# A change to a kernel

A Trainium2 kernel in Tile for eight cores. Each change is traced through the code before it is run; then its result is given, and at the end why.

## The inputs

From the reference program:

~~~python
kernel_name = 'mk_macaron_d1_jaxref_r8_4e8ae1'
~~~

The reference program's inputs, by name, type and shape, before any split over the cores:

~~~text
L0_attn_x: bfloat16 [4, 512, 128]
L0_attn_in_proj_w: bfloat16 [512, 128]
L0_attn_conv_w: bfloat16 [256, 1, 4]
L0_attn_conv_b: bfloat16 [256]
L0_attn_x_proj_w: bfloat16 [40, 256]
L0_attn_dt_proj_w: bfloat16 [256, 8]
L0_attn_dt_proj_b: bfloat16 [256]
L0_attn_A_log: bfloat16 [256, 16]
L0_attn_D: bfloat16 [256]
L0_attn_out_proj_w: bfloat16 [128, 256]
L0_ffn_gate_w: bfloat16 [8, 128]
L0_ffn_w1: bfloat16 [8, 512, 128]
L0_ffn_w2: bfloat16 [8, 128, 512]
L0_ffn_w3: bfloat16 [8, 512, 128]
~~~

## The kernel

This version passes the check below.

~~~python
from itertools import zip_longest
from concourse import mybir
import concourse.bass as bass
F32 = mybir.dt.float32
BF = mybir.dt.bfloat16
I32 = mybir.dt.int32
U32 = mybir.dt.uint32
AF = mybir.ActivationFunctionType
OP = mybir.AluOpType
AX = mybir.AxisListType
ET = mybir.EngineType
ALL8 = [list(range(8))]
def input_shard_spec():
    return {
        "L0_attn_x": (("core_a", "core_b"), "hbm", None),
        "L0_attn_A_log": ("hbm", None),
        "L0_attn_dt_proj_w": ("hbm", None),
        "L0_attn_dt_proj_b": ("hbm",),
        "L0_attn_D": ("hbm",),
    }
def weave(*gens):
    for _ in zip_longest(*gens):
        pass
def run(gen):
    for _ in gen:
        pass
def kernel(tc, ins, outs):
    nc = tc.nc
    ins = {k: v[(slice(None),) * len(v.shape)] for k, v in ins.items()}
    with tc.sbuf_pool(name="w", bufs=1) as wp, tc.sbuf_pool(name="a", bufs=1) as ap, \
            tc.sbuf_pool(name="d", bufs=3) as dp, tc.psum_pool(name="ps", bufs=1) as ps:
        with tc.manual_schedule(engines={ET.PE, ET.Activation, ET.DVE, ET.SP}):
            body(tc, nc, ins, outs, wp, ap, dp, ps)
def body(tc, nc, ins, outs, wp, ap, dp, ps):
    V, S, G, T = nc.vector, nc.scalar, nc.gpsimd, nc.tensor
    def pbank(tag="h", bufs=4, dt=F32, shape=(128, 512)):
        return ps.tile(list(shape), dt, name="ps_" + tag, tag=tag, bufs=bufs)
    def mbank(dt=F32, shape=(128, 512)):
        return pbank(tag="m", bufs=1, dt=dt, shape=shape)
    def ybank(shape=(128, 512)):
        return pbank(tag="y", bufs=1, shape=shape)
    def abank(shape=(128, 512)):
        return pbank(tag="acc", bufs=2, shape=shape)
    pool_ops = []
    x_bf = ap.tile([128, 2, 128], BF, name="x_bf")
    gw = wp.tile([8, 128], BF, name="gw")
    w1T = wp.tile([128, 1, 4096], BF, name="w1T")
    w3T = wp.tile([128, 1, 4096], BF, name="w3T")
    w2T = wp.tile([128, 4, 1024], BF, name="w2T")
    w1f = ins["L0_ffn_w1"].rearrange("e f h -> (e f) h")
    w3f = ins["L0_ffn_w3"].rearrange("e f h -> (e f) h")
    w2f = ins["L0_ffn_w2"].rearrange("e h f -> (e h) f")
    alog = wp.tile([128, 16], BF, name="alog")
    ipn = wp.tile([128, 4, 128], BF, name="ipn")
    opn = wp.tile([128, 256], BF, name="opn")
    xpn = wp.tile([32, 256], BF, name="xpn")
    xp8 = wp.tile([8, 256], BF, name="xp8")
    dtw = wp.tile([128, 8], BF, name="dtw")
    cw = wp.tile([128, 2, 4], BF, name="cw")
    vec = wp.tile([128, 4], BF, name="vec")
    def ld1(dst, src, a, b):
        nc.sync.dma_start_transpose(out=dst[:, :, a * 512:b * 512], in_=src[a * 512:b * 512])
    def ld2(a, b):
        nc.sync.dma_start_transpose(out=w2T[:, :, a * 128:b * 128], in_=w2f[a * 128:b * 128])
    nc.sync.dma_start(out=x_bf[:], in_=ins["L0_attn_x"].rearrange("b (j p) c -> p (b j) c", p=128))
    nc.scalar.dma_start(out=gw[:], in_=ins["L0_ffn_gate_w"])
    nc.scalar.dma_start(out=alog[:], in_=ins["L0_attn_A_log"])
    ld1(w1T, w1f, 0, 2)
    ld1(w3T, w3f, 0, 2)
    nc.sync.dma_start(out=ipn[:], in_=ins["L0_attn_in_proj_w"].rearrange("(c p) h -> p c h", p=128))
    nc.sync.dma_start(out=cw[:], in_=ins["L0_attn_conv_w"].rearrange("(c p) o k -> p c (o k)", p=128))
    ld2(0, 2)
    ld1(w1T, w1f, 2, 5)
    ld1(w3T, w3f, 2, 5)
    nc.sync.dma_start(out=dtw[:], in_=ins["L0_attn_dt_proj_w"])
    nc.sync.dma_start(out=xpn[:], in_=ins["L0_attn_x_proj_w"][8:40])
    nc.sync.dma_start(out=xp8[:], in_=ins["L0_attn_x_proj_w"][0:8])
    ld1(w1T, w1f, 5, 8)
    ld2(2, 5)
    nc.sync.dma_start(out=opn[:], in_=ins["L0_attn_out_proj_w"])
    nc.sync.dma_start(out=vec[:, 0:2], in_=ins["L0_attn_conv_b"].rearrange("(c p) -> p c", p=128))
    ld1(w3T, w3f, 5, 8)
    nc.sync.dma_start(out=vec[:, 2:3], in_=ins["L0_attn_dt_proj_b"].rearrange("(p o) -> p o", o=1))
    nc.sync.dma_start(out=vec[:, 3:4], in_=ins["L0_attn_D"].rearrange("(p o) -> p o", o=1))
    ld2(5, 8)
    S.preload_act_table_set("natural_log_exp_and_others")
    eps_t = wp.tile([128, 1], F32, name="eps_t")
    V.memset(eps_t[:], 1e-5)
    ones = wp.tile([128, 1], BF, name="ones")
    V.memset(ones[:], 1.0)
    onesf = wp.tile([128, 1], F32, name="onesf")
    V.memset(onesf[:], 1.0)
    xin = ap.tile([128, 515], BF, name="xin")
    V.memset(xin[:, 0:3], 0.0)
    pid_v = V.partition_id()
    b2 = V.snap((pid_v // 2) * 2)
    half = V.snap(pid_v % 2)
    oth = V.snap(1 - half)
    vhs = (half, oth)
    idb = wp.tile([128, 128], BF, name="idb")
    idf = wp.tile([128, 128], F32, name="idf")
    G.affine_select(out=idf[:], in_=onesf[:].broadcast_to([128, 128]), compare_op=OP.is_equal, fill=0.0, base=0,
                    pattern=[[-1, 128]], channel_multiplier=1)
    V.tensor_copy(idb[:], idf[:])
    iota8 = wp.tile([128, 8], F32, name="iota8")
    G.iota(iota8[:], pattern=[[1, 8]], base=0, channel_multiplier=0, allow_small_or_imprecise_dtypes=True)
    def g_stats(xt, js, mv):
        st = dp.tile([128, 2, 6], F32, name="st", tag="st")
        for j in js:
            V.bn_stats(st[:, j, :], xt[:, j, :])
        yield
        for j in js:
            V.bn_aggr(mv[:, j, :], st[:, j, :])
        yield
    def g_rstd_dve(mv, r, js):
        jl = slice(js[0], js[-1] + 1)
        n = len(js)
        v = dp.tile([128, n, 1], F32, name="v", tag="v")
        V.tensor_scalar(v[:], mv[:, jl, 1:2], 1e-5, None, OP.add)
        yield
        yb = dp.tile([128, n, 1], I32, name="yb", tag="yb")
        V.tensor_scalar(yb[:], v[:].bitcast(I32), 1, None, OP.logical_shift_right)
        yield
        yi = dp.tile([128, n, 1], I32, name="yi", tag="yi")
        V.tensor_scalar(yi[:], yb[:], -1.0, 1597463007.0, OP.mult, OP.add)
        yield
        y = yi[:].bitcast(F32)
        for it in range(2):
            t1 = dp.tile([128, n, 1], F32, name="t1", tag="t1")
            V.scalar_tensor_tensor(t1[:], y, -0.5, y, OP.mult, OP.mult)
            yield
            t2 = dp.tile([128, n, 1], F32, name="t2", tag="t2")
            V.tensor_tensor(t2[:], t1[:], v[:], OP.mult)
            yield
            yn = r[:, jl, :] if it == 1 else dp.tile([128, n, 1], F32, name="yn", tag="yn")[:]
            V.scalar_tensor_tensor(yn, t2[:], 1.5, y, OP.add, OP.mult)
            y = yn
            yield
    def rstd_act(mv, r, js):
        jl = slice(js[0], js[-1] + 1)
        lv = dp.tile([128, len(js), 1], F32, name="lv", tag="lv")
        S.activation(lv[:], mv[:, jl, 1:2], AF.Ln, bias=eps_t[:])
        S.activation(r[:, jl, :], lv[:], AF.Exp, scale=-0.5)
    def apply_ln(out, xt, mv, r, j):
        V.tensor_scalar(out[:, j, :], xt[:, j, :], mv[:, j, 0:1], r[:, j, :], OP.subtract, OP.mult)
    class F:
        pass
    def ffn_state():
        f = F()
        f.mv = ap.tile([128, 2, 2], F32, name="mv", tag="mv", bufs=2)
        f.r = ap.tile([128, 2, 1], F32, name="r", tag="r", bufs=2)
        f.xn = ap.tile([128, 2, 128], F32, name="xn", tag="xn", bufs=2)
        f.xnT = ap.tile([128, 2, 128], BF, name="xnT", tag="xnT", bufs=2)
        f.xnTf = ap.tile([128, 2, 128], F32, name="xnTf", tag="xnTf", bufs=2)
        f.wt = ap.tile([128, 2, 8], F32, name="wt", tag="wt", bufs=2)
        return f
    def transp(f, js):
        jl = slice(js[0], js[-1] + 1)
        pt = mbank(shape=(128, len(js), 128))
        for k, j in enumerate(js):
            T.transpose(pt[:, k, :], f.xn[:, j, :], idf[:])
        S.copy(f.xnT[:, jl, :], pt[:])
        V.tensor_copy(f.xnTf[:, jl, :], pt[:])
    def g_gate(f, js):
        n = len(js)
        jl = slice(js[0], js[-1] + 1)
        sp = mbank(shape=(128, n, 8))
        for k, j in enumerate(js):
            T.matmul(sp[:, k, :], f.xnTf[:, j, :], gT[:], start=True, stop=True)
        def tl(name, shape, dt=F32):
            return dp.tile([128] + list(shape), dt, name=name, tag="g_" + name, bufs=2)
        s = tl("s", (n, 8))
        V.tensor_copy(s[:], sp[:])
        yield
        top = tl("top", (n, 8))
        idx = tl("idx", (n, 8), U32)
        for k in range(n):
            V.max(top[:, k, :], s[:, k, :])
        yield
        for k in range(n):
            V.max_index(idx[:, k, :], top[:, k, :], s[:, k, :])
        SH = [128, n, 2, 8]
        tk = top[:, :, 0:2].unsqueeze(3).broadcast_to(SH)
        d = tl("d", (n, 2, 8))
        V.tensor_tensor(d[:], tk, top[:].unsqueeze(2).broadcast_to(SH), OP.subtract)
        yield
        ab = tl("ab", (n, 8))
        V.scalar_tensor_tensor(ab[:], top[:], -1.0, top[:], OP.mult, OP.max)
        th = tl("th", (n, 2, 8))
        S.activation(th[:], d[:], AF.Tanh, scale=0.5)
        yield
        idxf = tl("idxf", (n, 2))
        V.tensor_copy(idxf[:], idx[:, :, 0:2])
        fac = tl("fac", (n, 2, 8))
        V.tensor_tensor(fac[:], tk, ab[:].unsqueeze(2).broadcast_to(SH), OP.max)
        yield
        oh = tl("oh", (n, 2, 8))
        V.tensor_tensor(oh[:], iota8[:].unsqueeze(1).unsqueeze(1).broadcast_to(SH),
                        idxf[:].unsqueeze(3).broadcast_to(SH), OP.is_equal)
        keep = tl("keep", (n, 2, 8))
        V.scalar_tensor_tensor(keep[:], fac[:], 0.02, d[:], OP.mult, OP.is_ge)
        yield
        den = tl("den", (n, 2, 8))
        V.tensor_scalar(den[:], th[:], 1.0, -0.5, OP.add, OP.mult)
        V.memset(keep[:, :, 1, 0:1], 0.0)
        yield
        V.reciprocal(den[:], den[:])
        num = tl("num", (n, 2, 8))
        V.scalar_tensor_tensor(num[:], th[:], 1.0, keep[:], OP.subtract, OP.mult)
        yield
        ee = tl("ee", (n, 2, 8))
        V.tensor_tensor(ee[:], num[:], den[:], OP.mult)
        yield
        ssum = tl("ssum", (n, 2))
        V.tensor_reduce(ssum[:], ee[:], AX.X, OP.add)
        yield
        V.reciprocal(ssum[:], ssum[:])
        yield
        wk = tl("wk", (n, 2, 8))
        V.tensor_tensor(wk[:], oh[:], ssum[:].unsqueeze(3).broadcast_to(SH), OP.mult)
        yield
        V.tensor_tensor(f.wt[:, jl, :], wk[:, :, 0, :], wk[:, :, 1, :], OP.add)
        yield
    def unit_h1(f, e, j):
        h1 = pbank()
        for c in range(4):
            T.matmul(h1[:, c * 128:(c + 1) * 128], w1T[:, 0, e * 512 + c * 128:e * 512 + (c + 1) * 128],
                     f.xnT[:, j, :], start=True, stop=True)
        s1 = ap.tile([128, 512], BF, name="s1", tag="s1", bufs=16)
        S.activation(s1[:], h1[:], AF.Silu)
        return s1
    def unit_h3(e, rhs, s1, on_pool):
        h3 = pbank()
        for c in range(4):
            T.matmul(h3[:, c * 128:(c + 1) * 128], w3T[:, 0, e * 512 + c * 128:e * 512 + (c + 1) * 128],
                     rhs, start=True, stop=True)
        hh = ap.tile([128, 512], BF, name="hh", tag="hh", bufs=8)
        if on_pool:
            t3 = dp.tile([128, 512], BF, name="t3", tag="t3")
            S.copy(t3[:], h3[:])
            pool_ops.append(G.tensor_tensor(hh[:], t3[:], s1[:], OP.mult))
        else:
            V.tensor_tensor(hh[:], h3[:], s1[:], OP.mult)
        return hh
    def unit_y(e, hh, y, start, stop):
        for c in range(4):
            T.matmul(y, hh[:, c * 128:(c + 1) * 128], w2T[:, c, e * 128:(e + 1) * 128],
                     start=start and c == 0, stop=stop and c == 3)
    def warm(src, n):
        wpst = ybank()
        for _ in range(n):
            T.matmul(wpst[:], idb[:], src, start=True, stop=True)
    idb4 = idb[:].unsqueeze(1).broadcast_to([128, 4, 128])
    f = ffn_state()
    run(g_stats(x_bf, (0, 1), f.mv))
    rstd_act(f.mv, f.r, (0, 1))
    An = wp.tile([128, 16], F32, name="An")
    S.activation(An[:], alog[:], AF.Exp)
    S.preload_act_table_set("silu_and_others")
    gps = mbank(dt=BF, shape=(128, 8))
    T.transpose(gps[:], gw[:], idb[:8, :8])
    warm(idb4, 5)
    gT = wp.tile([128, 8], F32, name="gT")
    V.tensor_copy(gT[:], gps[:])
    for j in range(2):
        apply_ln(f.xn, x_bf, f.mv, f.r, j)
    transp(f, (0, 1))
    warm(idb4, 1)
    Ab = wp.tile([128, 16], BF, name="Ab")
    V.tensor_scalar(Ab[:], An[:], -1.0, None, OP.mult)
    R = wp.tile([128, 16, 8, 16], BF, name="R")
    RA = wp.tile([128, 16, 8, 16], BF, name="RA")
    for dst, src in ((R, ones[:].unsqueeze(1).broadcast_to([128, 128, 16])),
                     (RA, Ab[:].unsqueeze(1).broadcast_to([128, 128, 16]))):
        G.affine_select(out=dst[:].rearrange("p i a s -> p (i a) s"), in_=src, compare_op=OP.is_equal, fill=0.0, base=0,
                        pattern=[[-1, 128], [0, 16]], channel_multiplier=1)
    E0 = wp.tile([128, 248], BF, name="E0")
    G.affine_select(out=E0[:], in_=ones[:].broadcast_to([128, 248]), compare_op=OP.is_ge, fill=0.0, base=16 * 120,
                    pattern=[[-16, 248]], channel_multiplier=1)
    last_g = G.affine_select(out=E0[:], in_=E0[:], compare_op=OP.is_ge, fill=0.0, base=15 - 16 * 120,
                             pattern=[[16, 248]], channel_multiplier=-1)
    vecf = wp.tile([128, 4], F32, name="vecf")
    cwo = wp.tile([128, 2, 4], F32, name="cwo")
    wcn = wp.tile([128, 2, 4, 128], BF, name="wcn")
    ipz = wp.tile([128, 1, 128], BF, name="ipz")
    wc = wp.tile([128, 2, 4, 128], BF, name="wc")
    wz = wp.tile([128, 128], BF, name="wz")
    opT = wp.tile([128, 2, 128], BF, name="opT")
    xpT = wp.tile([128, 2, 32], BF, name="xpT")
    wB = wp.tile([128, 2, 8, 16], BF, name="wB")
    wC = wp.tile([128, 2, 8, 16], BF, name="wC")
    dtwT = wp.tile([8, 128], BF, name="dtwT")
    wdt = wp.tile([128, 2, 128], BF, name="wdt")
    dD = wp.tile([128, 128], BF, name="dD")
    def g_prep1():
        V.tensor_copy(ipz[:], ipn[:, bass.ds(half + 2, 1), :])
        for c in range(2):
            V.tensor_copy(cwo[:, c:c + 1, :], cw[:, bass.ds(vhs[c], 1), :])
        yield
        for c in range(2):
            for k in range(4):
                V.tensor_scalar(wcn[:, c:c + 1, k, :], ipn[:, bass.ds(vhs[c], 1), :], cwo[:, c, k:k + 1], None, OP.mult)
                if k % 2:
                    yield
    def g_prep2():
        for c in range(2):
            tp = mbank(dt=BF)
            for k in range(4):
                T.transpose(tp[:, k * 128:(k + 1) * 128], wcn[:, c, k, :], idb[:])
            V.tensor_copy(wc[:, c].rearrange("p k f -> p (k f)"), tp[:])
            yield
        tp = mbank(dt=BF, shape=(128, 3, 128))
        T.transpose(tp[:, 0], ipz[:, 0, :], idb[:])
        V.tensor_copy(wz[:], tp[:, 0])
        yield
        tp = mbank(dt=BF, shape=(128, 2, 32))
        for c in range(2):
            T.transpose(tp[:, c], xpn[:, c * 128:(c + 1) * 128], idb[:32, :32])
        V.tensor_copy(xpT[:], tp[:])
        yield
        dps = mbank(dt=BF, shape=(8, 128))
        T.transpose(dps[:], dtw[:], idb[:])
        V.tensor_copy(dtwT[:], dps[:])
        yield
        for c in range(2):
            V.tensor_copy(wB[:, c], xpT[:, bass.ds(vhs[c], 1), 0:16].broadcast_to([128, 8, 16]))
            V.tensor_copy(wC[:, c], xpT[:, bass.ds(vhs[c], 1), 16:32].broadcast_to([128, 8, 16]))
        yield
        wps2 = mbank(shape=(128, 2, 128))
        for c in range(2):
            T.matmul(wps2[:, c, :], xp8[:, c * 128:(c + 1) * 128], dtwT[:], start=True, stop=True)
        for c in range(2):
            V.tensor_copy(wdt[:, c:c + 1, :], wps2[:, bass.ds(vhs[c], 1), :])
        yield
        tp = mbank(dt=BF, shape=(128, 2, 128))
        for c in range(2):
            T.transpose(tp[:, c], opn[:, c * 128:(c + 1) * 128], idb[:])
        V.tensor_copy(opT[:], tp[:])
        yield
        for c in range(2):
            V.tensor_copy(vecf[:, c:c + 1], vec[:, bass.ds(vhs[c], 1)])
        V.tensor_copy(vecf[:, 2:4], vec[:, 2:4])
        V.tensor_scalar(dD[:], idb[:], vecf[:, 3:4], None, OP.mult)
        yield
    def g_ffn(f, resid, out, units, pool_set, look, side_steps, fill=None):
        gg = g_gate(f, (0, 1))
        next(gg)
        def chain():
            if fill is not None:
                yield from fill
            yield from gg
        side = chain()
        s1, tick = {}, 0
        todo = []
        ybanks, ycount, ycols = {}, {}, {}
        accs, acnt = {}, {0: 0, 1: 0}
        state = {"side": True, "nb": 0}
        outq = []
        def step_side(n):
            for _ in range(n):
                if state["side"] and next(side, "end") == "end":
                    state["side"] = False
        def do_y(e, j, hh):
            key = (j, e // 4)
            if key not in ybanks:
                if state["nb"] >= 2:
                    step_side(100)
                    flush_scale()
                ybanks[key] = ybank((128, 4, 128)) if state["nb"] % 2 == 0 else mbank(shape=(128, 4, 128))
                state["nb"] += 1
            unit_y(e, hh, ybanks[key][:, e % 4], True, True)
            ycount[key] = ycount.get(key, 0) + 1
            if ycount[key] == 4:
                todo.append((tick + 1, "scale", key, lambda: do_scale(key)))
        def do_scale(key):
            j, q = key
            if state["side"]:
                todo.append((tick + 1, "scale", key, lambda: do_scale(key)))
                return
            sc = ap.tile([128, 4, 128], BF, name="sc", tag="sc", bufs=3)
            V.tensor_tensor(sc[:], ybanks[key][:], f.wt[:, j, 4 * q:4 * q + 4].unsqueeze(2).broadcast_to([128, 4, 128]), OP.mult)
            todo.append((tick + 2, "acc", key, lambda: do_acc(key, sc)))
        def do_acc(key, sc):
            j, q = key
            if j not in accs:
                accs[j] = abank((128, 128))
            for k in range(4):
                T.matmul(accs[j][:], idb[:], sc[:, k, :], start=acnt[j] == 0, stop=acnt[j] == 7)
                acnt[j] += 1
            if acnt[j] == 8:
                V.tensor_tensor(out[:, j, :], accs[j][:], resid[:, j, :], OP.add)
                outq.append(j)
        def flush_scale():
            for it in [i for i in todo if i[1] == "scale"]:
                todo.remove(it)
                it[3]()
        def service(force=False):
            for it in sorted([i for i in todo if force or i[0] <= tick], key=lambda i: i[0]):
                todo.remove(it)
                it[3]()
        for n in range(-look, len(units)):
            m = n + look
            if m < len(units):
                s1[units[m]] = unit_h1(f, *units[m])
            if n < 0:
                step_side(side_steps)
                continue
            tick += 1
            e, j = units[n]
            on_pool = n in pool_set
            hh = unit_h3(e, f.xnT[:, j, :], s1[e, j], on_pool)
            todo.append((tick + (4 if on_pool else 2), "y", (e, j), lambda e=e, j=j, hh=hh: do_y(e, j, hh)))
            service()
            step_side(side_steps)
            while outq:
                yield outq.pop(0)
        step_side(100)
        while todo:
            tick += 1
            service()
            while outq:
                yield outq.pop(0)
    x1 = ap.tile([128, 2, 128], F32, name="x1")
    grp = lambda a, b: [(e, j) for e in range(a, b) for j in range(2)]
    for q in g_ffn(f, x_bf, x1, grp(0, 8), (1, 4, 7, 10, 12), 3, 2, g_prep1()):
        pass
    tc.hold_ready_signals(ALL8, pool_ops[-1].ins)
    xn2 = ap.tile([128, 2, 128], BF, name="xn2")
    mine = ap.tile([128, 2, 128], BF, name="mine")
    every = ap.tile([128, 2, 8, 128], BF, name="every")
    def exchange(pairs, after):
        with tc.collective(replica_groups=ALL8, shared_outs=[d for d, _ in pairs], sems=len(pairs)) as cc:
            ns = []
            for q, (dst, src) in enumerate(pairs):
                ns.append(cc.remote_dma_broadcast_einops(dst, src, remote_sem=cc.sems[q], repeat="R p f -> S p R f"))
            for q, (dst, src) in enumerate(pairs):
                cc.wait_inc(cc.sems[q], ns[q], acquire=[dst])
                after(q)
    S.preload_act_table_set("natural_log_exp_and_others")
    mv2 = ap.tile([128, 2, 2], F32, name="mv", tag="mv", bufs=2)
    r2 = ap.tile([128, 2, 1], F32, name="r", tag="r", bufs=2)
    run(g_stats(x1, (0, 1), mv2))
    rstd_act(mv2, r2, (0, 1))
    S.preload_act_table_set("silu_and_others")
    pt2 = mbank(dt=BF, shape=(128, 2, 128))
    for j in range(2):
        apply_ln(xn2, x1, mv2, r2, j)
        T.transpose(pt2[:, j], xn2[:, j, :], idb[:])
    V.tensor_copy(mine[:], pt2[:])
    def put_xin(j):
        V.tensor_copy(xin[:, 3:515].rearrange("p (r j t) -> p r j t", r=2, j=2)[:, :, j, :],
                      every[:, j, bass.ds(b2, 2), :])
    run(g_prep2())
    warm(mine[:].rearrange("p j t -> p (j t)").unsqueeze(1).broadcast_to([128, 2, 256]), 4)
    exchange([(every[:, j], mine[:, j, :]) for j in range(2)], put_xin)
    u = ap.tile([128, 2, 512], BF, name="u")
    sz = ap.tile([128, 512], BF, name="sz")
    dt_ = ap.tile([128, 512], BF, name="dt_")
    dtu = ap.tile([128, 512], BF, name="dtu")
    Br = ap.tile([128, 512], BF, name="Br")
    Cr = ap.tile([128, 512], BF, name="Cr")
    yg = ap.tile([128, 2, 2, 128], BF, name="yg")
    zp = pbank()
    T.matmul(zp[:], wz[:], xin[:, 3:515], start=True, stop=True)
    S.activation(sz[:], zp[:], AF.Silu)
    for c in range(2):
        up = pbank()
        for k in range(4):
            T.matmul(up[:], wc[:, c, k, :], xin[:, k:k + 512], start=(k == 0), stop=(k == 3))
        S.activation(u[:, c, :], up[:], AF.Silu, bias=vecf[:, c:c + 1])
    dtp, bps, cps, yp = pbank(), pbank(), ybank(), abank()
    for c in range(2):
        for p_, w_ in ((dtp, wdt[:, c, :]), (bps, wB[:, c].rearrange("p a b -> p (a b)")),
                       (cps, wC[:, c].rearrange("p a b -> p (a b)"))):
            T.matmul(p_[:], w_, u[:, c, :], start=(c == 0), stop=(c == 1))
    S.activation(dt_[:], dtp[:], AF.Softplus, bias=vecf[:, 2:3])
    V.tensor_copy(Br[:], bps[:])
    V.tensor_tensor(dtu[:], dt_[:], u[:, 0, :], OP.mult)
    V.tensor_copy(Cr[:], cps[:])
    T.matmul(yp[:], dD[:], u[:, 0, :], start=True, stop=False)
    S.preload_act_table_set("natural_log_exp_and_others")
    with tc.manual_schedule(engines={ET.Pool}):
        dBs, hss, dAs = {}, {}, {}
        ON_POOL = (3, 6, 9)
        pend = []
        def hc(i):
            hC = dp.tile([128, 512], BF, name="hC", tag="hC", bufs=8)
            if i in ON_POOL:
                G.tensor_tensor(hC[:], hss[i][:], Cr[:], OP.mult)
                pend.append((i + 10, i, hC))
            else:
                V.tensor_tensor(hC[:], hss[i][:], Cr[:], OP.mult)
                pend.append((i + 6, i, hC))
        nmm = 0
        for i in range(24):
            if i < 16:
                p1 = pbank()
                T.matmul(p1[:], RA[:, i].rearrange("p a b -> p (a b)"), dt_[:], start=True, stop=True)
                warm(dt_[:], 1)
                p2 = pbank()
                T.matmul(p2[:], R[:, i].rearrange("p a b -> p (a b)"), dtu[:], start=True, stop=True)
                dA = dp.tile([128, 512], F32, name="dA", tag="dA", bufs=8)
                dAs[i] = dA
                dB = dp.tile([128, 512], BF, name="dB", tag="dB", bufs=8)
                dBs[i] = dB
                S.activation(dA[:], p1[:], AF.Exp)
                if i == 0:
                    V.tensor_tensor(dB[:], p2[:], Br[:], OP.mult)
                else:
                    dx = dp.tile([128, 512], BF, name="dx", tag="dx", bufs=6)
                    S.copy(dx[:], p2[:])
                    G.tensor_tensor(dB[:], dx[:], Br[:], OP.mult)
            if 1 <= i <= 16:
                hs = dp.tile([128, 512], BF, name="hs", tag="hs", bufs=8)
                V.tensor_tensor_scan(hs[:], dAs[i - 1][:], dBs[i - 1][:], 0.0, OP.mult, OP.add)
                hss[i - 1] = hs
            if i >= 2 and i - 2 < 16 and i - 2 not in ON_POOL:
                hc(i - 2)
            if i >= 6 and i - 6 in ON_POOL:
                hc(i - 6)
            for it in [q for q in pend if q[0] <= i]:
                pend.remove(it)
                nmm += 1
                T.matmul(yp[:], E0[:, 120 - 8 * it[1]:248 - 8 * it[1]], it[2][:], start=False, stop=(nmm == 16))
    assert nmm == 16
    for j in range(2):
        V.tensor_tensor(yg[:, j], yp[:].rearrange("p (r j t) -> p r j t", r=2, j=2)[:, :, j, :],
                        sz[:].rearrange("p (r j t) -> p r j t", r=2, j=2)[:, :, j, :], OP.mult)
    yall = ap.tile([128, 2, 8, 256], BF, name="yall")
    yo = ap.tile([128, 2, 2, 128], BF, name="yo")
    x2 = ap.tile([128, 2, 128], F32, name="x2")
    x3 = ap.tile([128, 2, 128], BF, name="x3")
    f = ffn_state()
    ygf = yg[:].rearrange("p j r t -> p (j r t)")
    warm(ygf, 5)
    def out_proj(j):
        V.tensor_copy(yo[:, j].unsqueeze(2), yall[:, j, bass.ds(b2, 2), :].rearrange("p c (r t) -> p c r t", r=2)[:, :, bass.ds(half, 1), :])
        op_ = pbank(shape=(128, 128))
        for c in range(2):
            T.matmul(op_[:], yo[:, j, c, :], opT[:, c, :], start=(c == 0), stop=(c == 1))
        V.tensor_tensor(x2[:, j, :], op_[:], x1[:, j, :], OP.add)
        run(g_stats(x2, (j,), f.mv))
        if j == 0:
            warm(ygf, 2)
    exchange([(yall[:, j], yg[:, j].rearrange("p r t -> p (r t)")) for j in range(2)], out_proj)
    warm(ygf, 4)
    rstd_act(f.mv, f.r, (0, 1))
    S.preload_act_table_set("silu_and_others")
    for j in range(2):
        apply_ln(f.xn, x2, f.mv, f.r, j)
    transp(f, (0, 1))
    warm(ygf, 1)
    fin = ap.tile([128, 2, 8, 128], BF, name="fin")
    ov = outs[0][:, :, :].rearrange("b (h j p) c -> j p (b h) c", j=2, h=2)
    col = lambda j, a, b: [(e, j) for e in range(a, b)]
    for j in g_ffn(f, x2, x3, col(0, 0, 8) + col(1, 0, 8), (1, 3, 6, 9, 12), 3, 2):
        def store(q):
            nc.sync.dma_start(out=ov[j], in_=fin[:, j])
        exchange([(fin[:, j], x3[:, j, :])], store)
~~~

## The check

Each version is built for the chip and then run in the instruction-level simulator with its race detector on. The run must end, and the outputs must be finite and agree with the reference within bounds. A version can fail by a data race, a semaphore race, a deadlock, NaN or inf, wrong values, a read of memory that it has not written, or a refusal by the build. The simulator fills memory that was never written with NaN and refuses most reads of bytes that still belong to an earlier tile. Tile gives a tile its slot at its first write; tiles of one tag take their slots in the order in which the code first writes them, while other ready work may be reordered; a deadlock over slots is found when the kernel is built.

## Change 1, to the kernel above

~~~diff
--- before.py
+++ after.py
@@ -42,6 +42,8 @@
     def abank(shape=(128, 512)):
         return pbank(tag="acc", bufs=2, shape=shape)
     pool_ops = []
+    def abank_bf(shape):
+        return pbank(tag="acc", bufs=2, dt=BF, shape=shape)
     x_bf = ap.tile([128, 2, 128], BF, name="x_bf")
     gw = wp.tile([8, 128], BF, name="gw")
     w1T = wp.tile([128, 1, 4096], BF, name="w1T")
@@ -303,52 +305,47 @@
                 if k % 2:
                     yield
     def g_prep2():
-        for c in range(2):
-            tp = mbank(dt=BF)
+        tp = abank_bf((128, 8, 128))
+        for c in range(2):
             for k in range(4):
-                T.transpose(tp[:, k * 128:(k + 1) * 128], wcn[:, c, k, :], idb[:])
-            V.tensor_copy(wc[:, c].rearrange("p k f -> p (k f)"), tp[:])
-            yield
-        tp = mbank(dt=BF, shape=(128, 3, 128))
-        T.transpose(tp[:, 0], ipz[:, 0, :], idb[:])
-        V.tensor_copy(wz[:], tp[:, 0])
-        yield
-        tp = mbank(dt=BF, shape=(128, 2, 32))
-        for c in range(2):
-            T.transpose(tp[:, c], xpn[:, c * 128:(c + 1) * 128], idb[:32, :32])
-        V.tensor_copy(xpT[:], tp[:])
-        yield
-        dps = mbank(dt=BF, shape=(8, 128))
-        T.transpose(dps[:], dtw[:], idb[:])
-        V.tensor_copy(dtwT[:], dps[:])
+                T.transpose(tp[:, c * 4 + k], wcn[:, c, k, :], idb[:])
+        V.tensor_copy(wc[:].rearrange("p c k f -> p (c k f)"), tp[:].rearrange("p a f -> p (a f)"))
+        yield
+        tp = abank_bf((128, 512))
+        T.transpose(tp[:, 0:128], ipz[:, 0, :], idb[:])
+        T.transpose(tp[:8, 128:256], dtw[:], idb[:])
+        for c in range(2):
+            T.transpose(tp[:, 256 + c * 32:288 + c * 32], xpn[:, c * 128:(c + 1) * 128], idb[:32, :32])
+        V.tensor_copy(wz[:], tp[:, 0:128])
+        V.tensor_copy(dtwT[:], tp[:8, 128:256])
+        yield
+        V.tensor_copy(xpT[:].rearrange("p c f -> p (c f)"), tp[:, 256:320])
+        wps2 = abank((128, 2, 128))
+        for c in range(2):
+            T.matmul(wps2[:, c, :], xp8[:, c * 128:(c + 1) * 128], dtwT[:], start=True, stop=True)
+        for c in range(2):
+            V.tensor_copy(wdt[:, c:c + 1, :], wps2[:, bass.ds(vhs[c], 1), :])
         yield
         for c in range(2):
             V.tensor_copy(wB[:, c], xpT[:, bass.ds(vhs[c], 1), 0:16].broadcast_to([128, 8, 16]))
             V.tensor_copy(wC[:, c], xpT[:, bass.ds(vhs[c], 1), 16:32].broadcast_to([128, 8, 16]))
         yield
-        wps2 = mbank(shape=(128, 2, 128))
-        for c in range(2):
-            T.matmul(wps2[:, c, :], xp8[:, c * 128:(c + 1) * 128], dtwT[:], start=True, stop=True)
-        for c in range(2):
-            V.tensor_copy(wdt[:, c:c + 1, :], wps2[:, bass.ds(vhs[c], 1), :])
-        yield
+    def prep3():
         tp = mbank(dt=BF, shape=(128, 2, 128))
         for c in range(2):
             T.transpose(tp[:, c], opn[:, c * 128:(c + 1) * 128], idb[:])
         V.tensor_copy(opT[:], tp[:])
-        yield
         for c in range(2):
             V.tensor_copy(vecf[:, c:c + 1], vec[:, bass.ds(vhs[c], 1)])
         V.tensor_copy(vecf[:, 2:4], vec[:, 2:4])
         V.tensor_scalar(dD[:], idb[:], vecf[:, 3:4], None, OP.mult)
-        yield
-    def g_ffn(f, resid, out, units, pool_set, look, side_steps, fill=None):
+    def g_ffn(f, resid, out, units, pool_set, look, side_steps, fill=((), ())):
         gg = g_gate(f, (0, 1))
         next(gg)
         def chain():
-            if fill is not None:
-                yield from fill
+            yield from fill[0]
             yield from gg
+            yield from fill[1]
         side = chain()
         s1, tick = {}, 0
         todo = []
@@ -396,8 +393,9 @@
                 it[3]()
         def service(force=False):
             for it in sorted([i for i in todo if force or i[0] <= tick], key=lambda i: i[0]):
-                todo.remove(it)
-                it[3]()
+                if it in todo:
+                    todo.remove(it)
+                    it[3]()
         for n in range(-look, len(units)):
             m = n + look
             if m < len(units):
@@ -409,7 +407,7 @@
             e, j = units[n]
             on_pool = n in pool_set
             hh = unit_h3(e, f.xnT[:, j, :], s1[e, j], on_pool)
-            todo.append((tick + (4 if on_pool else 2), "y", (e, j), lambda e=e, j=j, hh=hh: do_y(e, j, hh)))
+            todo.append((tick + (3 if on_pool else 2), "y", (e, j), lambda e=e, j=j, hh=hh: do_y(e, j, hh)))
             service()
             step_side(side_steps)
             while outq:
@@ -422,7 +420,9 @@
                 yield outq.pop(0)
     x1 = ap.tile([128, 2, 128], F32, name="x1")
     grp = lambda a, b: [(e, j) for e in range(a, b) for j in range(2)]
-    for q in g_ffn(f, x_bf, x1, grp(0, 8), (1, 4, 7, 10, 12), 3, 2, g_prep1()):
+    for q in g_ffn(f, x_bf, x1, [(0, 0), (1, 0), (0, 1), (1, 1), (2, 0), (3, 0), (2, 1), (3, 1),
+                                   (4, 0), (4, 1), (5, 0), (6, 0), (7, 0), (5, 1), (6, 1), (7, 1)],
+                   (1, 4, 6, 9, 11, 13), 3, 3, (g_prep1(), g_prep2())):
         pass
     tc.hold_ready_signals(ALL8, pool_ops[-1].ins)
     xn2 = ap.tile([128, 2, 128], BF, name="xn2")
@@ -436,6 +436,7 @@
             for q, (dst, src) in enumerate(pairs):
                 cc.wait_inc(cc.sems[q], ns[q], acquire=[dst])
                 after(q)
+    warm(idb4, 6)
     S.preload_act_table_set("natural_log_exp_and_others")
     mv2 = ap.tile([128, 2, 2], F32, name="mv", tag="mv", bufs=2)
     r2 = ap.tile([128, 2, 1], F32, name="r", tag="r", bufs=2)
@@ -450,8 +451,8 @@
     def put_xin(j):
         V.tensor_copy(xin[:, 3:515].rearrange("p (r j t) -> p r j t", r=2, j=2)[:, :, j, :],
                       every[:, j, bass.ds(b2, 2), :])
-    run(g_prep2())
-    warm(mine[:].rearrange("p j t -> p (j t)").unsqueeze(1).broadcast_to([128, 2, 256]), 4)
+    prep3()
+    warm(mine[:].rearrange("p j t -> p (j t)").unsqueeze(1).broadcast_to([128, 2, 256]), 5)
     exchange([(every[:, j], mine[:, j, :]) for j in range(2)], put_xin)
     u = ap.tile([128, 2, 512], BF, name="u")
     sz = ap.tile([128, 512], BF, name="sz")
~~~

### Trace

1. Hunks in order.
   - `abank_bf`: a BF tile on PSUM tag `acc`, bufs=2.
   - `g_prep2`: transposes move from tag `m` to `acc`, in three tiles (8x128 BF, 512 BF, 2x128 F32). The `wdt` block moves ahead of `wB`/`wC`. The `opT`, `vecf` and `dD` work moves to `prep3` on `mbank`.
   - `g_ffn`: `fill` becomes a pair, with part two after the gate.
   - `service`: tests `if it in todo`.
   - Pool delay goes from 4 to 3.
   - First FFN: new unit order, six pool units, side_steps 3, `g_prep2()` as second fill.
   - `warm(idb4, 6)` is added, `prep3()` replaces `run(g_prep2())`, and one warm count goes from 4 to 5.

2. PSUM space. Tags are h 4, m 1, y 1, acc 2, which is 8 banks. `(128, 8, 128)` BF is 8*128*2 = 2048 bytes, exactly one bank. The second tile is 1024 bytes, and `wps2` is 2*128*4 = 1024. The count of banks is unchanged.

3. New operands of the first tile. `T.transpose(tp[:, c * 4 + k], wcn[:, c, k, :], idb[:])` writes 128 BF columns at byte 256*(4c+k). All eight blocks are written before the copy of 1024 elements. `wc[:].rearrange("p c k f -> p (c k f)")` has order c, k, f, which matches index c*4+k. Values land where `wc[:, c, k, :]` later reads them.

4. The second tile. `ipz` fills columns 0..127. `dtw` [128, 8] fills `tp[:8, 128:256]`. `xpn` [32, 128] slices fill 256..287 and 288..319. Reads are 0:128, `[:8, 128:256]` and 256:320, so each read byte is written. Could later transposes in the same bank damage earlier ones? The Trainium skill's PSUM page says a 2-byte transpose clears bits, not data, and overwrites in 4-byte words; each of these starts on a 4-byte boundary with an even count and unit step. Data of the other columns stays.

5. Moved reads. `wps2` reads `xp8` (a DMA) and `dtwT`, copied in the previous step. `wB`/`wC` read `xpT`, which is copied at the top of the third step. `ipz` and `wcn` come from `g_prep1`, which `yield from fill[0]` drains before the gate and before `fill[1]`. Every name has its writer earlier in code.

6. Side count in the first FFN. `g_prep1` yields 1 + 4 = 5. After `next(gg)` the gate has 12 yields. `g_prep2` has 4. Total 21, and the 22nd call ends. Trips n = -3, -2, -1 give 9; n=0 12, n=1 15, n=2 18, n=3 21, n=4 ends. So prep2 starts at n=2 and `state["side"]` is False from tick 5.

7. Could `accs` collide with prep2 tiles in tag `acc`, and wait on each other? `do_scale` re-queues while `state["side"]`, and `do_acc` is only queued after a scale. So the order of first writes is tp, tp, wps2, accs[0], accs[1], then later `yp`. `wps2` needs the first tile released by the `wc` copy, which is earlier on DVE; `accs[0]` needs the `xpT` copy; `accs[1]` needs the `wdt` copies. Every release precedes its waiter in code, so the in-order engines form no cycle.

8. Could the single `y` and `m` banks be reclaimed before they are scaled under the new unit order? Due tick is n+3, or n+4 for pool units 1, 4, 6, 9, 11, 13:
   - n0 3, n1 5, n2 5, n3 6, n4 8, n5 8, n6 10, n7 10, n8 11.
   - Key (0,0) takes `y` at tick 3; key (1,0) takes `m` at tick 5.
   - (0,0) holds e=0,1,2,3 (n0, n1, n4, n5), full at tick 8, scaled at tick 9.
   - (1,0) holds n2, n3, n6, n7, full at tick 10, scale due 11.

9. Tick 11 is the tight trip. The snapshot holds n8's y (queued at tick 9) and then the (1,0) scale (queued at tick 10); the stable sort puts y first. `do_y` sees `nb` = 2, runs `step_side(100)` and `flush_scale()`, which removes and runs the (1,0) scale. The snapshot still lists it. A bare `todo.remove(it)` would raise there; `if it in todo:` skips it. The new key (0,1) then takes `y`, scaled at tick 9.

10. Last trips. n9 is due 13 and opens (1,1) in `m`, whose (1,0) scale ran at tick 11. (0,1) is n8, n10, n11, n12, full at tick 15; (1,1) is n9, n13, n14, n15, full at tick 18 in the closing `while todo`. Each `acnt[j]` reaches 8 over two keys of four. Start falls on count 0 and stop on 7, in separate banks for j=0 and j=1.

11. Second FFN with delay 3, pool (1, 3, 6, 9, 12), side_steps 2. n3 and n4 are both due 7, n3 queued first, so (0,0) is full before (0,1) opens in `m`. The gate ends at n=3 (call 13 of 14). (0,0) is scaled at tick 8; (0,1) is full at 10. At tick 11 n8 opens (1,0), flushing (0,1) as in step 9. n12, due 16, opens (1,1) in `m`, already scaled. The default `((), ())` makes both `yield from` empty.

12. Slots. `hh` has 8: unit n+8 is emitted at tick n+9, after unit n's y at n+4 at most. `s1` has 16, all units fit. `sc` has 3 of four tiles; the fourth follows the first tile's `do_acc`. `t3` has 3, released by Pool ops whose inputs come earlier.

13. `prep3` and warms. `mbank` in `prep3` follows `pt2`, whose reader `V.tensor_copy(mine[:], pt2[:])` is earlier. `opT`, `vecf`, `dD` precede their readers after the exchange. `warm(idb4, 6)` takes `y` after key (0,1) was scaled. `hold_ready_signals` names the op of n=13, the last appended. No hand semaphore changes; the builder's inside is not printed.

14. Weights in PE order. prep2 now waits mid-FFN for `dtw`, `xpn`, `xp8`. Their DMAs sit on the SP queue and depend on no compute, so that wait ends.

15. Weighing. The riskiest new access is reuse of `acc`, `y` and `m` around the earlier flush. `if state["side"]:` closes the first and `if it in todo:` the second. No fault was found; the forecast is a pass.

Verdict before the run: it passes the check (chance of passing: 88 in 100).

### Result

The version passed the check.

## Why change 1 passed

A near version deadlocked:

~~~text
concourse.bass_interp.DeadlockException: Deadlock detected!
Tile ps_m_454 (needed by I-455, InstMatmult from kernel.py::415) is waiting for a slot of tag 'm' of pool 'ps' (bufs=1); all of that tag's slots are held by ps_m_449.
If the tiles on a line above must be live at the same time, raise bufs= for their tag or give some of them another tag.
Core 0, ins I-456, InstTensorCopy from kernel.py::416 deadlocked waiting for instruction I-455, InstMatmult from kernel.py::415 to complete in instruction I-456
Core 0, ins I-457, InstTensorCopy from kernel.py::419 deadlocked waiting for instruction I-456, InstTensorCopy from kernel.py::416 to start in instruction I-457
[cut]
~~~

From that version to this one:

~~~diff
--- before.py
+++ after.py
@@ -340,100 +340,4 @@
         V.tensor_copy(vecf[:, 2:4], vec[:, 2:4])
         V.tensor_scalar(dD[:], idb[:], vecf[:, 3:4], None, OP.mult)
-    def warm(src, n):
-        wpst = ybank()
-        for _ in range(n):
-            T.matmul(wpst[:], idb[:], src, start=True, stop=True)
-    idb4 = idb[:].unsqueeze(1).broadcast_to([128, 4, 128])
-    f = ffn_state()
-    run(g_stats(x_bf, (0, 1), f.mv))
-    rstd_act(f.mv, f.r, (0, 1))
-    An = wp.tile([128, 16], F32, name="An")
-    S.activation(An[:], alog[:], AF.Exp)
-    S.preload_act_table_set("silu_and_others")
-    gps = mbank(dt=BF, shape=(128, 8))
-    T.transpose(gps[:], gw[:], idb[:8, :8])
-    warm(idb4, 5)
-    gT = wp.tile([128, 8], F32, name="gT")
-    V.tensor_copy(gT[:], gps[:])
-    for j in range(2):
-        apply_ln(f.xn, x_bf, f.mv, f.r, j)
-    transp(f, (0, 1))
-    warm(idb4, 1)
-    Ab = wp.tile([128, 16], BF, name="Ab")
-    V.tensor_scalar(Ab[:], An[:], -1.0, None, OP.mult)
-    R = wp.tile([128, 16, 8, 16], BF, name="R")
-    RA = wp.tile([128, 16, 8, 16], BF, name="RA")
-    for dst, src in ((R, ones[:].unsqueeze(1).broadcast_to([128, 128, 16])),
-                     (RA, Ab[:].unsqueeze(1).broadcast_to([128, 128, 16]))):
-        G.affine_select(out=dst[:].rearrange("p i a s -> p (i a) s"), in_=src, compare_op=OP.is_equal, fill=0.0, base=0,
-                        pattern=[[-1, 128], [0, 16]], channel_multiplier=1)
-    E0 = wp.tile([128, 248], BF, name="E0")
-    G.affine_select(out=E0[:], in_=ones[:].broadcast_to([128, 248]), compare_op=OP.is_ge, fill=0.0, base=16 * 120,
-                    pattern=[[-16, 248]], channel_multiplier=1)
-    last_g = G.affine_select(out=E0[:], in_=E0[:], compare_op=OP.is_ge, fill=0.0, base=15 - 16 * 120,
-                             pattern=[[16, 248]], channel_multiplier=-1)
-    vecf = wp.tile([128, 4], F32, name="vecf")
-    cwo = wp.tile([128, 2, 4], F32, name="cwo")
-    wcn = wp.tile([128, 2, 4, 128], BF, name="wcn")
-    ipz = wp.tile([128, 1, 128], BF, name="ipz")
-    wc = wp.tile([128, 2, 4, 128], BF, name="wc")
-    wz = wp.tile([128, 128], BF, name="wz")
-    opT = wp.tile([128, 2, 128], BF, name="opT")
-    xpT = wp.tile([128, 2, 32], BF, name="xpT")
-    wB = wp.tile([128, 2, 8, 16], BF, name="wB")
-    wC = wp.tile([128, 2, 8, 16], BF, name="wC")
-    dtwT = wp.tile([8, 128], BF, name="dtwT")
-    wdt = wp.tile([128, 2, 128], BF, name="wdt")
-    dD = wp.tile([128, 128], BF, name="dD")
-    def g_prep1():
-        V.tensor_copy(ipz[:], ipn[:, bass.ds(half + 2, 1), :])
-        for c in range(2):
-            V.tensor_copy(cwo[:, c:c + 1, :], cw[:, bass.ds(vhs[c], 1), :])
-        yield
-        for c in range(2):
-            for k in range(4):
-                V.tensor_scalar(wcn[:, c:c + 1, k, :], ipn[:, bass.ds(vhs[c], 1), :], cwo[:, c, k:k + 1], None, OP.mult)
-                if k % 2:
-                    yield
-    def g_prep2():
-        for c in range(2):
-            tp = mbank(dt=BF)
-            for k in range(4):
-                T.transpose(tp[:, k * 128:(k + 1) * 128], wcn[:, c, k, :], idb[:])
-            V.tensor_copy(wc[:, c].rearrange("p k f -> p (k f)"), tp[:])
-            yield
-        tp = mbank(dt=BF, shape=(128, 3, 128))
-        T.transpose(tp[:, 0], ipz[:, 0, :], idb[:])
-        V.tensor_copy(wz[:], tp[:, 0])
-        yield
-        tp = mbank(dt=BF, shape=(128, 2, 32))
-        for c in range(2):
-            T.transpose(tp[:, c], xpn[:, c * 128:(c + 1) * 128], idb[:32, :32])
-        V.tensor_copy(xpT[:], tp[:])
-        yield
-        dps = mbank(dt=BF, shape=(8, 128))
-        T.transpose(dps[:], dtw[:], idb[:])
-        V.tensor_copy(dtwT[:], dps[:])
-        yield
-        for c in range(2):
-            V.tensor_copy(wB[:, c], xpT[:, bass.ds(vhs[c], 1), 0:16].broadcast_to([128, 8, 16]))
-            V.tensor_copy(wC[:, c], xpT[:, bass.ds(vhs[c], 1), 16:32].broadcast_to([128, 8, 16]))
-        yield
-        wps2 = mbank(shape=(128, 2, 128))
-        for c in range(2):
-            T.matmul(wps2[:, c, :], xp8[:, c * 128:(c + 1) * 128], dtwT[:], start=True, stop=True)
-        for c in range(2):
-            V.tensor_copy(wdt[:, c:c + 1, :], wps2[:, bass.ds(vhs[c], 1), :])
-        yield
-        tp = mbank(dt=BF, shape=(128, 2, 128))
-        for c in range(2):
-            T.transpose(tp[:, c], opn[:, c * 128:(c + 1) * 128], idb[:])
-        V.tensor_copy(opT[:], tp[:])
-        yield
-        for c in range(2):
-            V.tensor_copy(vecf[:, c:c + 1], vec[:, bass.ds(vhs[c], 1)])
-        V.tensor_copy(vecf[:, 2:4], vec[:, 2:4])
-        V.tensor_scalar(dD[:], idb[:], vecf[:, 3:4], None, OP.mult)
-        yield
     def g_ffn(f, resid, out, units, pool_set, look, side_steps, fill=((), ())):
         gg = g_gate(f, (0, 1))
~~~

The change runs `g_prep2` inside the first FFN, where tag `m` (one slot) also serves as a y bank. The most fragile place is that overlap. `tp = abank_bf((128, 8, 128))` and its two followers keep it right: they take tag `acc`, whose later users `accs` come only after `state["side"]` is false.

The near version had a second copy of the set-up block, whose old `def g_prep2()` rebound the name. Seven of its nine pieces then used `mbank` (the `wB`/`wC` and `vecf` pieces take no PSUM tile), and the generator had 9 yields instead of 4. With three calls per trip, calls 1 to 17 are `g_prep1` (5) and the gate (12), so the `dps` piece is call 22, at n=4, tick 5. In that same tick `service()` ran earlier and the y of unit (0, 1) opened key (1, 0) in `m`.

The message fits: I-455 is the `dps` transpose, I-456 the `dtwT` copy, I-457 the `wB` copy. The holder ps_m_449 is that y bank, since in code order it is the `m` tile first written just before `dps`. It is freed only by its scale, which needs three more expert results issued later on the same PE queue, hence the cycle. The rule, from the message: a tag with bufs=1 gives no second slot while the first tile is live. Here the new `g_prep2` ends at call 22 and asks for no `m` slot.

On a chip. No chip run of this version is shown, and a pass in the simulator leaves that open.

The trace in hindsight. Step 7 decided it, with step 6's count: `g_prep2`'s tiles and `accs` follow one another in tag `acc`, each released earlier in code. Recounted: 5 + 12 + 4 = 21 yields, ending at call 22, n=4; key (1, 0) opens at tick 5 and fills at tick 10. The trace did not name the cycle that the old `m` tiles would have made there, though steps 6 and 8 hold the numbers for it. The pass settles the `acc` reuse, the flush inside `service` and the second FFN's delay of 3 in the simulator; step 14's waits on DMAs end too.

To carry over. When preparatory work is interleaved into a loop that holds a single-slot PSUM tag across several trips, count the trip at which each piece asks for a tile and check that no piece asks for that tag while it is held; also check that no later duplicate definition rebinds the generator.
